# A change to a kernel

A Trainium2 kernel in raw Bass. Each change is traced through the code before it is run; then its result is given, and at the end why.

## The inputs

From the reference program:

~~~python
kernel_name = 'mk_flamingo_gated_d1_seqx_r4_e9f7d0'
~~~

The reference program's inputs, by name, type and shape:

~~~text
x: float32 [4, 512, 256]
ctx_1024: float32 [4, 512, 256]
mask_Bx1xSxS2_ik1: int32 [4, 1, 512, 512]
g_xattn: float32 [1]
g_ffn: float32 [1]
L0_xattn_adj: float32 [512, 512]
L0_xattn_Wq: float32 [256, 256]
L0_xattn_bq: float32 [256]
L0_xattn_Wk: float32 [256, 256]
L0_xattn_bk: float32 [256]
L0_xattn_Wv: float32 [256, 256]
L0_xattn_bv: float32 [256]
L0_xattn_Wo: float32 [256, 256]
L0_xattn_bo: float32 [256]
L0_ffn_gate_w: float32 [8, 256]
L0_ffn_w1: float32 [8, 256, 1024]
L0_ffn_b1: float32 [8, 1024]
L0_ffn_w2: float32 [8, 1024, 256]
L0_ffn_b2: float32 [8, 256]
~~~

## The kernel

This version passes the check below. Parts that the changes do not touch are left out, as marked.

~~~python
from contextlib import ExitStack
import concourse.bass as bass
from concourse import mybir
ALU = mybir.AluOpType
ACT = mybir.ActivationFunctionType
AX = mybir.AxisListType
F32 = mybir.dt.float32
BF16 = mybir.dt.bfloat16
I32 = mybir.dt.int32
ds = bass.ds
P = 128
EPS = 1e-5
SHUT = -1e30
BIG = 3e38
K_PARTS = (3, 3, 2)
PAIRS = sum(K_PARTS)
def build(nc, x, ctx_in, mask, g_xattn, g_ffn, adj, Wq, bq, Wk, bk, Wv, bv, Wo, bo,
          gate_w, w1, b1, w2, b2, out):
    B, S, E = x.shape
    X, _, DFF = w1.shape
    D = P // PAIRS
    H = E // D
    QT = S // P
    EC = E // P
    FC = DFF // P
    TOK = B * S
    NT = TOK // P
    SLOTS = NT + X - 1
    SLOTS_R = SLOTS + SLOTS % 2
    HG = 4
    NG = H // HG
    QH = 2
    GROUPS = QH * NG
    QPG = QT // QH
    TPG = QPG * HG
    TILES = GROUPS * TPG
    HALF = S // QH
    VW = 32
    assert (D, H, E, S) == (16, 16, 256, 512)
    NB = 6
    NS = 3
    NTB = 2
    LT = 4
    LE = 4
    LP = LE + 1
    LO = LP + QT
    LAG = LO + 1
    DVE_COPIES = (1, 4)
    def dve_copies(n):
        return n // 8 * len(DVE_COPIES) + sum(1 for i in range(n % 8) if i in DVE_COPIES)
    def act_copies(n):
        return n - dve_copies(n)
    def before(n, bufs):
        t = n % TILES
        if t >= bufs:
            return n - bufs
        if n < TILES:
            return None
        return n - t - 1 - (TILES - 1 - t) % bufs
    SETUP = 6
    NEXT = 8
    TAIL_A = [(13, "heads", 0), (14, "heads", 1), (17, "turn", 0), (18, "turn", 1), (21, "out", 0),
              (22, "out", 1), (30, "normed", 0), (31, "normed", 1), (35, "gate", (0, 1)), (41, "rank", 0)]
    USES = sorted([(10, "values", 0), (11, "values", 1)] + TAIL_A
# ... lines 65 to 69 left out
    LAST_USES = [u for u in USES if not u[1].startswith("next")]
    NEXT_USES = [(k, w, a) for k, w, a in USES if w.startswith("next")]
    ACT_AT, VE_AT, ACT_QK_AT, VE_QK_AT = 0, 1, 0, 2
    ROW_STEPS = {26: 0, 27: 1, 56: 2, 57: 3}
    SHIFT_STEP, EXP_STEP, PICK_STEP = 36, 35, 38
    STATS_STEP, NORM_STEP = 15, 20
    assert min(USES)[0] >= LAG and max(USES)[0] + 3 < LAG + TILES
    PER = len(USES)
    LAST_SHIFT = len(LAST_USES) - PER
    assert PER % 2 == 0 and len(NEXT_USES) == NEXT
    def at_step(uses, n):
        return [(i, w, a) for i, (k, w, a) in enumerate(uses) if k == n]
    def ready(b, i):
        return b * PER + (SETUP + NEXT + i + 1)
    def free(b, i):
        return b * (PER // 2) + (SETUP + NEXT + i) // 2
    with ExitStack() as st:
        def sb(name, shape, dt=F32):
            return st.enter_context(nc.sbuf_tensor(name, shape, dt))
        def sem(name):
            return st.enter_context(nc.semaphore(name))
# ... lines 91 to 113 left out
        mv = sb("mv", [P, QT, 2])
        rstd = sb("rstd", [P, QT])
        early = prob[:].rearrange("p n s -> p (n s)")
        zrow = early[0:1, 0:2 * E]
        gate_r = early[0:X, 2 * E:3 * E]
        rowsm = early[0:X * FC + 2 * EC, 3 * E:3 * E + P]
        colsm = sb("colsm", [P, X * FC + 4])
        gateT = sb("gateT", [P, EC, X])
        bvb = sb("bvb", [P, E])
# ... lines 123 to 125 left out
        logit = sb("logit", [P, QT, X])
        b1c = colsm[:, 0:X * FC]
        bqc = colsm[:, X * FC:X * FC + EC]
        bkc = colsm[:, X * FC + EC:X * FC + 2 * EC]
        rows = sb("rows", [P, 2, 2 * E])
# ... lines 131 to 135 left out
        hT = adjm[:].rearrange("p t s -> p (t s)").rearrange("p (u c t) -> p u c t", u=2, c=FC)
        xgT = xT[:].rearrange("p k (u t) -> p u k t", u=4)[:, 0:2]
# ... lines 138 to 142 left out
        rstd2 = sb("rstd2", [P, 2])
        ids = sb("ids", [P, B + 1, QT], I32)
        pair = sb("pair", [P, QT, 2], I32)
        posi = sb("posi", [P, QT], I32)
        empty = sb("empty", [P, TOK * X // P, 2], I32)
        slots = sb("slots", [P, SLOTS_R, 2], I32)
        eid = sb("eid", [P, SLOTS_R], I32)
        base_i = sb("base_i", [P, SLOTS_R], I32)
        gidx = sb("gidx", [P, 2], I32)
        sidx = sb("sidx", [P, 2], I32)
        ltri = sb("ltri", [P, P], BF16)
        ones = sb("ones", [P, P], BF16)
        onehot = sb("onehot", [P, QT, X], BF16)
# ... lines 156 to 161 left out
        dead = sb("dead", [P, B + 1])
        iot = sb("iot", [P, SLOTS_R], I32)
        key, place = (sb(n, [P, QT, X]) for n in ("key", "place"))
        mx, sm, em, km, wt, posf = (sb(n, [P, QT]) for n in ("mx", "sm", "em", "km", "wt", "posf"))
# ... lines 166 to 169 left out
        bank = [st.enter_context(nc.psum_tensor(f"bank{i}", [P, 512], F32)) for i in range(8)]
        sc_bank, tr_bank, pv_bank, sp_bank = bank[0:NS], bank[NS:NS + NTB], bank[5], bank[6:8]
        part_d = nc.dram_tensor("part_d", [2, 2, 3, D, H, S], BF16, kind="Internal").ap()
        rows_d = nc.dram_tensor("rows_d", [TOK + 1, 2 * E], F32, kind="Internal").ap()
        slot_d = nc.dram_tensor("slot_d", [X * TOK + P, 2], I32, kind="Internal").ap()
        x_v = x.rearrange("b (t p) e -> b p t e", p=P)
        c_v = ctx_in.rearrange("b (t p) e -> b p t e", p=P)
# ... lines 177 to 181 left out
        (s_wraw, s_small, s_bcast, s_x, s_ctx, s_mask, s_const, s_m, s_stat, s_mv, s_rstd,
         s_xn, s_p0, s_rest, s_p1, s_parts, s_stack, s_adjm, s_penal, s_v, s_score,
         s_xT, s_masked, s_exp, s_trans, s_cact, s_cdve, s_pv, s_osb, s_tg, s_vinit, s_first) = [
            sem(n) for n in (
                "wraw", "small", "bcast", "x", "ctx", "mask", "const", "m", "stat", "mv",
                "rstd", "xn", "p0", "rest", "p1", "parts", "stack", "adjm", "penal", "v",
                "score", "xT", "masked", "exp", "trans", "cact", "cdve", "pv", "osb", "tg", "vinit", "first")]
        s_waited = [sem("waited0"), sem("waited1")]
        s_partd, s_adj, t_x, t_out = ([sem(f"{n}{k}") for k in range(2)]
                                      for n in ("partd", "adj", "t_xres", "t_out"))
        r_fill, f_free = sem("r_fill"), sem("f_free")
        s_eps, t_eps, s_half = sem("eps"), sem("t_eps"), sem("half")
        s_md = [sem("md0"), sem("md1")]
        (t_rinv, t_attn, t_atT, t_x1, t_stat, t_mv, t_rstd, t_row, t_x2T, t_rowfree, r_dve, t_ones) = [
            sem("t_" + n) for n in (
                "rinv", "attn", "atT", "x1", "stat", "mv", "rstd", "row", "x2T", "rowfree", "r_dve", "ones")]
        (r_exp, r_sub, r_oh, r_pair, r_scat, r_free, r_ids, r_init, r_eid, r_w2,
         r_b2, r_mx, r_st, r_wt) = [sem("r_" + n) for n in (
             "exp", "sub", "oh", "pair", "scat", "free", "ids", "init", "eid",
             "w2", "b2", "mx", "st", "wt")]
        r_slots = [sem("r_slots0"), sem("r_slots1")]
        (f_xt, f_xgT, f_h, f_hT, f_y, f_tmp, f_out, f_gi, f_si) = [
            sem("f_" + n) for n in ("xt", "xgT", "h", "hT", "y", "tmp", "out", "gi", "si")]
        f_w1 = [sem("f_w1_0"), sem("f_w1_1")]
        f_row = [sem("f_row0"), sem("f_row1")]
        f_sc = [sem("f_sc0"), sem("f_sc1")]
        block = st.enter_context(nc.Block())
        def wait_apart(eng, s, value):
            eng.wait_ge(s, value)
            eng.sem_inc(s_waited[eng is nc.vector], 1)
        STACKED = 16 * 2 * len(K_PARTS)
        def tile_of(n):
            g, r = divmod(n % TILES, TPG)
            qh, hg = divmod(g, NG)
            q2, j = divmod(r, HG)
            return g, qh * QPG + q2, q2, hg * HG + j, j
        @block.sync
        def _(sp):
# ... lines 220 to 222 left out
            sp.dma_start(cin[:], c_v[0]).then_inc(s_ctx, 16)
            sp.dma_start(rowsm[0:X * FC, :], b1.rearrange("x (c p) -> (x c) p", p=P)).then_inc(s_small, 16)
            sp.dma_start(rowsm[X * FC:X * FC + EC, :], bq.rearrange("(c p) -> c p", p=P)).then_inc(s_small, 16)
            sp.dma_start(rowsm[X * FC + EC:X * FC + 2 * EC, :], bk.rearrange("(c p) -> c p", p=P)).then_inc(s_small, 16)
            sp.dma_start(gate_r, gate_w).then_inc(s_small, 16)
            sp.dma_start(maski[:], m_v[0]).then_inc(s_mask, 16)
            def load_adj(q0, q1):
                sp.dma_start(adjm[:, q0:q1], adj_v[:, q0:q1]).then_inc(s_adj[q0 > 0], 16)
# ... lines 231 to 236 left out
            def part_out(b, par, m, t):
                sp.wait_ge(s_parts, b * 4 + (2 * m + t + 1))
                for a in range(3):
                    sp.dma_start(part_d[par, t, a, :, m * (H // EC):(m + 1) * (H // EC)].rearrange(
                        "o d h s -> (o h) d s"), parts[:, t, m, a]).then_inc(s_partd[t], 16)
            def stack_in(par, t, h0, h1, done):
                at = 0
                for part, n in enumerate(K_PARTS):
                    if t == 0:
                        src = part_d[par, t, part, :, h0:h1].rearrange(
                            "o d h s -> o d (h s)").to_broadcast([n, D, (h1 - h0) * S])
                    else:
                        src = part_d[par, t, 0:n, :, h0:h1].rearrange("o a d h s -> (o a) d (h s)")
                    sp.dma_start(stack[D * at:D * (at + n), par, t, h0:h1].rearrange(
                        "p o h s -> p (o h s)"), src).then_inc(done, 16)
                    at += n
            def stack_parts(b, par):
                for m in range(EC):
                    for t in range(2):
                        part_out(b, par, m, t)
                for t in range(2):
                    sp.wait_ge(s_partd[t], b * 96 + 96)
                    stack_in(par, t, 0, H, s_stack)
            for m in range(EC):
                for t in range(2):
                    part_out(0, ds(0, 1), m, t)
                for t in range(2):
                    sp.wait_ge(s_partd[t], 48 * (m + 1))
                    stack_in(ds(0, 1), t, m * H // EC, (m + 1) * H // EC, (s_first, s_stack)[m])
            def load_xres(t, u):
                sp.dma_start(xres[:, u], xt_v[ds(t, 1)].rearrange("b p e -> p (b e)")).then_inc(t_x[u], 16)
            def tail_pair(b, t, k, nxt):
                for u in range(2):
                    sp.wait_ge(t_x1, b * 4 + k + u + 1)
                    if nxt is not None:
                        load_xres(nxt + u, u)
                for u in range(2):
                    sp.wait_ge(t_row, b * 4 + k + u + 1)
                    sp.dma_start(rows_d[ds((t + u) * P, P), :], rows[:, u]).then_inc(t_out[u], 16)
                for u in range(2):
                    sp.wait_ge(t_out[u], b * 32 + (8 * k + 16))
                    sp.wait_ge(t_x2T, b * 4 + k + u + 1)
                    sp.sem_inc(t_rowfree, 1)
            for u in range(2):
                load_xres(NT - 2 + u, u)
            with sp.Fori(0, B - 1) as b:
                sp.wait_ge(s_p0, b * 4 + 4)
                sp.dma_start(xin[:], x_v[ds(b + 1, 1)].rearrange("b p t e -> p (b t) e")).then_inc(s_x, 16)
                sp.dma_start(cin[:], c_v[ds(b + 1, 1)].rearrange("b p t e -> p (b t) e")).then_inc(s_ctx, 16)
                sp.wait_ge(s_adjm, b * QT + QT)
                sp.dma_start(maski[:], m_v[ds(b + 1, 1)].rearrange("b p t e -> p (b t) e")).then_inc(s_mask, 16)
                tail_pair(b, (b * QT + (NT - 2)) % NT, 0, b * QT)
                sp.wait_ge(s_masked, b * TILES + TILES // 2)
# ... lines 290 to 294 left out
            def load_w2(e):
                sp.dma_start(w2s[:, e], w2[e].rearrange("(c p) f -> p c f", p=P)).then_inc(r_w2, 16)
            last = B - 1
            tail_pair(last, last * QT - 2, 0, last * QT)
            sp.wait_ge(s_score, last * TILES)
            for e in range(X // 2):
                load_w2(e)
            tail_pair(last, last * QT, 2, last * QT + 2)
            sp.wait_ge(s_adjm, B * QT)
            sp.dma_start(b2b, b2.rearrange("(o x) e -> o (x e)", o=1).to_broadcast([P, X * E]).rearrange(
                "p (x e) -> p x e", x=X)).then_inc(r_b2, 16)
            sp.wait_ge(s_score, B * TILES)
            for e in range(X // 2, X):
                load_w2(e)
            tail_pair(B, NT - 2, 0, None)
            sp.wait_ge(r_eid, 1)
            def load_slots(s, u):
                at = sp.value_load(base_i[0:1, ds(s, 1)], min_val=0, max_val=X * TOK)
                sp.dma_start(slots[:, ds(s, 1), :].rearrange("p s a -> p (s a)"),
                             slot_d[ds(at, P), :]).then_inc(r_slots[u], 16)
            def load_w1(s, u):
                e = sp.value_load(eid[0:1, ds(s, 1)], min_val=0, max_val=X - 1)
                sp.dma_start(w1s[:, u], w1_v[ds(e, 1)].rearrange("x p k f -> p (x k) f")).then_inc(f_w1[u], 16)
            sp.wait_ge(r_free, B + 2)
            for u in range(2):
                load_slots(u, u)
            for u in range(2):
                load_w1(u, u)
            with sp.Fori(0, (SLOTS - 3) // 2) as i:
                for u in range(2):
                    sp.wait_ge(f_h, i * (2 * FC) + FC * (u + 1))
                    load_slots(i * 2 + (u + 2), u)
                    load_w1(i * 2 + (u + 2), u)
            sp.wait_ge(f_h, FC * (SLOTS - 2))
            load_slots(SLOTS - 1, 0)
            load_w1(SLOTS - 1, 0)
            for u in range(2):
                sp.wait_ge(f_sc[u], 16 * ((SLOTS + 1 - u) // 2))
        @block.gpsimd
        def _(po):
# ... lines 335 to 348 left out
            def numbers(dst, width, step, base):
                nonlocal n
                po.wait_ge(s_const, n)
                po.iota(iot[:, 0:width], pattern=[[step, width]], base=base,
                        channel_multiplier=0).then_inc(s_const, 1)
                po.wait_ge(s_const, n + 1)
                po.tensor_copy(dst, iot[:, 0:width]).then_inc(s_const, 1)
                n += 2
# ... lines 357 to 366 left out
            po.memset(logit[:], 0.0).then_inc(t_ones, 1)
            po.memset(empty[:, :, 0], TOK).then_inc(r_init, 1)
            po.memset(empty[:, :, 1], 0).then_inc(r_init, 1)
            po.memset(zrow, 0.0).then_inc(r_init, 1)
            po.wait_ge(r_init, 3)
            po.dma_start(slot_d[0:X * TOK].rearrange("(p s) a -> p s a", p=P), empty[:]).then_inc(r_fill, 16)
            po.dma_start(slot_d[X * TOK:], empty[:, 0]).then_inc(r_fill, 16)
            po.dma_start(rows_d[TOK:TOK + 1, :], zrow).then_inc(r_fill, 16)
            def masks(b, q0, q1):
                wait_apart(po, s_adj[q0 > 0], b * 16 + 16)
                for qt in range(q0, q1):
                    mf = maski[:, qt].bitcast(F32)
                    po.tensor_scalar(mf, maski[:, qt], 0.0, SHUT, ALU.is_equal, ALU.mult).then_inc(s_penal, 1)
                    po.wait_ge(s_penal, b * QT + qt + 1)
                    po.tensor_tensor(adjm[:, qt], mf, adjm[:, qt], ALU.add).then_inc(s_adjm, 1)
            def norm(b):
                wait_apart(po, s_mv, b * QT + QT)
                po.tensor_scalar(mv[:, :, 1], mv[:, :, 1], EPS, None, ALU.add).then_inc(s_eps, 1)
                po.wait_ge(s_eps, b + 1)
                po.tensor_tensor(rstd[:], mv[:, :, 1], minus_half[:], ALU.pow).then_inc(s_rstd, 1)
            def split(b, i, t, m, nxt):
                k = 2 * m + t + 1
                wait_apart(po, s_md[i % 2], free(b, i) + 1)
                po.tensor_copy(parts[:, t, m, 1], rest[:]).then_inc(s_p1, 1)
                po.wait_ge(s_p1, nxt * 4 + k)
                po.tensor_tensor(parts[:, t, m, 2], rest[:], parts[:, t, m, 1], ALU.subtract).then_inc(s_parts, 1)
            def splits(b, uses, nxt):
                for i, what, k in uses:
                    if what in ("next q", "next k"):
                        split(b, i, int(what == "next k"), k, nxt)
# ... lines 397 to 401 left out
            def tail_rstd(b, k):
                for u in range(2):
                    wait_apart(po, t_mv, b * 4 + k + u + 1)
                    po.tensor_scalar(mv2[:, u, 1:2], mv2[:, u, 1:2], EPS, None, ALU.add).then_inc(t_eps, 1)
                    po.wait_ge(t_eps, b * 4 + k + u + 1)
                    po.tensor_tensor(rstd2[:, u:u + 1], mv2[:, u, 1:2], minus_half[:, 0:1],
                                     ALU.pow).then_inc(t_rstd, 1)
            def to_slots(b):
                po.tensor_copy(pair[:, :, 0], ids[:, ds(b, 1), :].rearrange("p b t -> p (b t)")).then_inc(r_ids, 1)
                po.wait_ge(r_ids, b + 1)
                po.wait_ge(r_wt, b + 1)
                wait_apart(po, r_pair, b + 1)
                for t in range(QT):
                    po.indirect_dma_start(slot_d, bass.IndirectOffsetOnAxis(ap=posi[:, t:t + 1], axis=0),
                                          pair[:, t], None, bounds_check=X * TOK - 1,
                                          oob_is_err=False).then_inc(r_scat, 16)
                po.wait_ge(r_scat, b * (16 * QT) + 16 * QT)
                po.sem_inc(r_free, 1)
            po.wait_ge(r_fill, 48)
            with po.Fori(0, B - 1) as b:
                norm(b + 1)
                tail_rstd(b, 0)
# ... lines 424 to 431 left out
            tail_rstd(B - 1, 2)
            tail_rstd(B, 0)
            to_slots(B)
            def gather(s, i, u):
                po.wait_ge(r_slots[u], i * 16 + 16)
                po.tensor_copy(gidx[:, u:u + 1], slots[:, ds(s, 1), 0]).then_inc(f_gi, 1)
                wait_apart(po, f_gi, s + 1)
                po.indirect_dma_start(rows[:, u], None, rows_d,
                                      bass.IndirectOffsetOnAxis(ap=gidx[:, u:u + 1], axis=0)
                                      ).then_inc(f_row[u], 16)
            def scatter(s, u):
                po.tensor_copy(sidx[:, u:u + 1], slots[:, ds(s, 1), 0]).then_inc(f_si, 1)
                wait_apart(po, f_si, s + 1)
                po.indirect_dma_start(out_v, bass.IndirectOffsetOnAxis(ap=sidx[:, u:u + 1], axis=0),
                                      orow[:, u], None, bounds_check=TOK - 1,
                                      oob_is_err=False).then_inc(f_sc[u], 16)
            def scattered(i, u):
                po.wait_ge(f_sc[u], i * 16 + 16)
                po.sem_inc(f_free, 1)
            for u in range(2):
                gather(u, 0, u)
            with po.Fori(0, (SLOTS - 3) // 2) as i:
                for u in range(2):
                    po.wait_ge(f_out, i * 2 + u + 1)
                    gather(i * 2 + (u + 2), i + 1, u)
                    scatter(i * 2 + u, u)
                    scattered(i, u)
            for s in range(SLOTS - 3, SLOTS):
                po.wait_ge(f_out, s + 1)
                if s + 2 < SLOTS:
                    gather(s + 2, s // 2 + 1, s % 2)
                scatter(s, s % 2)
                scattered(s // 2, s % 2)
        @block.tensor
        def _(pe):
            def bank_free(b, i):
                k = SETUP + NEXT + i
                if not isinstance(b, int) or b > 0 or k >= 2:
                    pe.wait_ge(s_md[k % 2], free(b, i))
                return sp_bank[k % 2]
# ... lines 472 to 489 left out
            def turn_in(b, i, src, k):
                o = bank_free(b, i)
                for t in range(QT):
                    mm = pe.transpose(o[:, t * P:(t + 1) * P], src[:, t, k * P:(k + 1) * P], ident[:])
                mm.then_inc(s_m, 1)
            def project(b, i, w, src, m, k):
                o = bank_free(b, i) if k == 0 else sp_bank[i % 2]
                mm = pe.matmul(o[:], wT[:, w, k, m * P:(m + 1) * P], src[:, k],
                               start=k == 0, stop=k == EC - 1)
                if k == EC - 1:
                    mm.then_inc(s_m, 1)
# ... lines 501 to 517 left out
            def next_rest(b, i, what, k):
                if what == "next q":
                    project(b, i, 0, xT, k, 1)
                if what == "next k":
                    project(b, i, 1, cT, k, 1)
            def values(b, i, h):
                o = bank_free(b, i)
                for t in range(2):
                    for k in range(EC):
                        mm = pe.matmul(o[:, t * E:(t + 1) * E], cT[:, k, (2 * h + t) * P:(2 * h + t + 1) * P],
                                       wT[:, 2, k], start=k == 0, stop=k == EC - 1)
                mm.then_inc(s_m, 1)
            def tail_use(b, i, what, k):
                if what == "rank":
                    pe.wait_ge(r_oh, b + 1)
                    o = bank_free(b, i)
                    for t in range(QT):
                        pe.matmul(o[:, QT * X:(QT + 1) * X], ones[:], onehot[:, t], start=t == 0,
                                  stop=t == QT - 1)
                    pe.matmul(o[:, 0:QT * X], ltri[:], onehot[:].rearrange("p t x -> p (t x)"), start=True,
                              stop=False)
                    for t in range(QT - 1):
                        for t2 in range(t + 1, QT):
                            mm = pe.matmul(o[:, t2 * X:(t2 + 1) * X], ones[:], onehot[:, t], start=False,
                                           stop=t == QT - 2)
                    mm.then_inc(s_m, 1)
                    return
                if what == "gate":
                    pe.wait_ge(t_x2T, b * 4 + k[-1] + 1)
                    o = bank_free(b, i)
                    for j, kk in enumerate(k):
                        for c in range(EC):
                            mm = pe.matmul(o[:, j * X:(j + 1) * X], x2T[:, kk % 2, c], gateT[:, c],
                                           start=c == 0, stop=c == EC - 1)
                    mm.then_inc(s_m, 1)
                    return
                u = k % 2
                if what == "heads":
                    o = bank_free(b, i)
                    for a in range(NG):
                        mm = pe.transpose(o[:, a * P:(a + 1) * P], o_sb[:, a, int(k < 2), u * P:(u + 1) * P],
                                          ident[:])
                if what == "turn":
                    pe.wait_ge(t_attn, b * 4 + k + 1)
                    o = bank_free(b, i)
                    for c in range(EC):
                        mm = pe.transpose(o[:, c * P:(c + 1) * P], attn[:, u, c * P:(c + 1) * P], ident[:])
                if what == "out":
                    pe.wait_ge(t_atT, b * 4 + k + 1)
                    o = bank_free(b, i)
                    for c in range(EC):
                        mm = pe.matmul(o[:, 0:E], atT[:, u, c], wT[:, 3, c], start=c == 0, stop=c == EC - 1)
                if what == "normed":
                    pe.wait_ge(t_row, b * 4 + k + 1)
                    o = bank_free(b, i)
                    for c in range(EC):
                        mm = pe.transpose(o[:, c * P:(c + 1) * P], rows[:, u, E + c * P:E + (c + 1) * P],
                                          ident[:])
                mm.then_inc(s_m, 1)
            def scores(b, par, n):
                g, qt, q2, h, j = tile_of(n)
                m = n % TILES % NS
                if before(n, NS) is not None:
                    pe.wait_ge(s_masked, b * TILES + (before(n, NS) + 1))
                q = stack[:, par, 0, h, qt * P:(qt + 1) * P].rearrange("p o q -> p (o q)")
                k = stack[:, par, 1, h, :].rearrange("p o q -> p (o q)")
                pe.matmul(sc_bank[m][:], q, k, start=True, stop=True).then_inc(s_score, 1)
            def transposes(b, n):
                pe.wait_ge(s_exp, b * TILES + n + 1)
                if n >= NTB:
                    if (n - NTB) % 8 in DVE_COPIES:
                        pe.wait_ge(s_cdve, b * dve_copies(TILES) + dve_copies(n - NTB + 1))
                    else:
                        pe.wait_ge(s_cact, b * act_copies(TILES) + act_copies(n - NTB + 1))
                for c in range(QT):
                    mm = pe.transpose(tr_bank[n % NTB][:, c * P:(c + 1) * P], prob[:, n % TILES % NB, c * P:(c + 1) * P],
                                      ident[:])
                mm.then_inc(s_trans, 1)
            def weigh(b, g, c):
                if c == 0:
                    pe.wait_ge(s_cact, b * act_copies(TILES) + act_copies(TPG * (g + 1)))
                    pe.wait_ge(s_cdve, b * dve_copies(TILES) + dve_copies(TPG * (g + 1)))
                    pe.wait_ge(s_osb, b * GROUPS + (g + 2))
                hg = g % NG
                for j in range(HG):
                    mm = pe.matmul(pv_bank[32 * j:32 * j + 32, (g % 2) * HALF:(g % 2 + 1) * HALF],
                                   vals[:, c, hg * HG + j, :], pt[:, g % 2, c, j, :],
                                   start=c == 0, stop=c == QT - 1)
                if c == QT - 1:
                    mm.then_inc(s_pv, 1)
            def step(b, n, uses, last=False):
                if n < TILES or not last:
                    if n == 0:
# ... lines 611 to 642 left out
            for n in range(LAG, LO + TILES):
                step(B - 1, n, LAST_USES, True)
            pe.wait_ge(s_osb, B * GROUPS + 2)
            for i, (n, what, k) in enumerate(TAIL_A):
                tail_use(B, i + LAST_SHIFT, what, k)
            def expert(s, i, u):
                e = pe.value_load(eid[0:1, ds(s, 1)], min_val=0, max_val=X - 1)
                pe.wait_ge(f_row[u], i * 16 + 16)
                for k in range(EC):
                    mm = pe.transpose(bank[4 * u][:, k * P:(k + 1) * P], rows[:, u, E + k * P:E + (k + 1) * P],
                                      ident[:])
                mm.then_inc(f_xt, 1)
                pe.wait_ge(f_w1[u], i * 16 + 16)
                pe.wait_ge(f_xgT, s + 1)
                for c in range(FC):
                    o = bank[4 * u + 1 + c // 4][:, (c % 4) * P:(c % 4 + 1) * P]
                    for k in range(EC):
                        mm = pe.matmul(o, w1s[:, u, k, c * P:(c + 1) * P], xgT[:, u, k],
                                       start=k == 0, stop=k == EC - 1)
                    mm.then_inc(f_h, 1)
                for c in range(FC):
                    pe.wait_ge(f_hT, s * FC + c + 1)
                    mm = pe.matmul(bank[4 * u + 3][:, 0:E], hT[:, u, c],
                                   w2s[:, ds(e, 1), c, :].rearrange("p x e -> p (x e)"),
                                   start=c == 0, stop=c == FC - 1)
                mm.then_inc(f_y, 1)
            pe.wait_ge(r_eid, 1)
            pe.wait_ge(r_w2, 16 * X)
            with pe.Fori(0, SLOTS // 2) as i:
                for u in range(2):
                    expert(i * 2 + u, i, u)
            expert(SLOTS - 1, SLOTS // 2, 0)
        @block.scalar
        def _(act):
            for w in range(4):
# ... lines 678 to 680 left out
            act.wait_ge(s_m, 5)
            act.activation(colsm[:], sp_bank[0][:, 0:X * FC + 2 * EC], ACT.Copy).then_inc(s_tg, 1)
            act.wait_ge(s_tg, 1)
            act.activation(bqc, bqc, ACT.Copy, scale=float(D) ** -0.5).then_inc(s_md[0], 1)
# ... lines 685 to 702 left out
            def tail_use(b, i, what, k):
                if what not in ("turn", "normed"):
                    return
                act.wait_ge(s_m, ready(b, i))
                dst, done = (atT, t_atT) if what == "turn" else (x2T, t_x2T)
                act.activation(dst[:, k % 2], sp_bank[i % 2][:, 0:E].rearrange("p (k q) -> p k q", k=EC),
                               ACT.Copy).then_inc(done, 1)
                act.wait_ge(done, b * 4 + k + 1)
                act.sem_inc(s_md[i % 2], 1)
            def route_exp(b):
                act.wait_ge(r_sub, b + 1)
                act.activation(logit[:], logit[:], ACT.Exp).then_inc(r_exp, 1)
            def step(b, n, uses, last=False):
                c = n - LE
                if 0 <= c and (c < TILES or not last) and c % 8 not in DVE_COPIES:
# ... lines 718 to 748 left out
            for n in range(LAG, LO + TILES):
                step(B - 1, n, LAST_USES, True)
            for i, (n, what, k) in enumerate(TAIL_A):
                tail_use(B, i + LAST_SHIFT, what, k)
            route_exp(B)
            def expert(s, i, u):
                e = act.value_load(eid[0:1, ds(s, 1)], min_val=0, max_val=X - 1)
                act.wait_ge(f_xt, s + 1)
                act.activation(xgT[:, u], bank[4 * u][:, 0:E].rearrange("p (k q) -> p k q", k=EC),
                               ACT.Copy).then_inc(f_xgT, 1)
                for c in range(FC):
                    if c % 4 == 0:
                        act.wait_ge(f_h, s * FC + c + 4)
                    act.activation(hT[:, u, c], bank[4 * u + 1 + c // 4][:, (c % 4) * P:(c % 4 + 1) * P],
                                   ACT.Relu, bias=b1c[:, ds(e * FC + c, 1)]).then_inc(f_hT, 1)
            act.wait_ge(r_eid, 1)
            with act.Fori(0, SLOTS // 2) as i:
                for u in range(2):
                    expert(i * 2 + u, i, u)
            expert(SLOTS - 1, SLOTS // 2, 0)
        @block.vector
        def _(ve):
            def norm_stats(b):
                ve.wait_ge(s_x, b * 16 + 16)
                for t in range(QT):
                    ve.bn_stats(stats[:, t], xin[:, t]).then_inc(s_stat, 1)
                for t in range(QT):
                    wait_apart(ve, s_stat, b * QT + t + 1)
                    ve.bn_aggr(mv[:, t], stats[:, t]).then_inc(s_mv, 1)
            def norm(b):
                ve.wait_ge(s_rstd, b + 1)
                for t in range(QT):
                    ve.tensor_scalar(xin[:, t], xin[:, t], mv[:, t, 0:1], rstd[:, t:t + 1],
                                     ALU.subtract, ALU.mult).then_inc(s_xn, 1)
            def next_use(b, i, what, m, nxt):
                if what not in ("next q", "next k"):
                    return
                t = int(what == "next k")
                k = 2 * m + t + 1
                ve.wait_ge(s_p0, nxt * 4 + k)
                if not isinstance(nxt, int) or k > 1:
                    ve.wait_ge(s_parts, nxt * 4 + (k - 1))
                ve.scalar_tensor_tensor(out=rest[:], in0=sp_bank[i % 2][:], scalar=(bqc, bkc)[t][:, m:m + 1],
                                        in1=parts[:, t, m, 0], op0=ALU.add, op1=ALU.subtract
                                        ).then_inc(s_md[i % 2], 1)
            def values(b, i, h):
                ve.wait_ge(s_m, ready(b, i))
                for t in range(2):
                    ins = ve.tensor_tensor(vals[:, 2 * h + t, :, 0:D],
                                           sp_bank[i % 2][:, t * E:(t + 1) * E].rearrange("p (h d) -> p h d", d=D),
                                           bvb[:].rearrange("p (h d) -> p h d", d=D), ALU.add)
                    ins.then_inc((s_rest, s_v)[t], 1)
                ve.wait_ge(s_v, b * 2 + h + 1)
                ve.wait_ge(s_rest, b * 2 + h + 1)
                ve.sem_inc(s_md[i % 2], 1)
            def tail_use(b, i, what, k):
                o = sp_bank[i % 2]
                if what == "heads":
                    u = k % 2
                    o4 = o[:].rearrange("p (h w) -> p h w", w=VW)
                    ve.wait_ge(s_m, ready(b, i))
                    ve.reciprocal(rinv[:, u], o4[:, :, D]).then_inc(t_rinv, 1)
                    ve.wait_ge(t_rinv, b * 4 + k + 1)
                    ve.tensor_tensor(attn[:, u].rearrange("p (h d) -> p h d", d=D), o4[:, :, 0:D],
                                     rinv[:, u].rearrange("p (h o) -> p h o", o=1).to_broadcast([P, H, D]),
                                     ALU.mult).then_inc(t_attn, 1)
                    ve.wait_ge(t_attn, b * 4 + k + 1)
                    ve.sem_inc(s_md[i % 2], 1)
                if what == "out":
                    u = k % 2
                    r = rows[:, u]
                    ve.wait_ge(s_m, ready(b, i))
                    ve.wait_ge(t_x[u], b * 32 + (8 * (k - u) + 16))
                    ve.wait_ge(t_rowfree, b * 4 + k + 1)
                    ve.tensor_tensor(r[:, 0:E], o[:, 0:E], bob[:], ALU.add).then_inc(s_md[i % 2], 1)
                    ve.wait_ge(s_md[i % 2], free(b, i) + 1)
                    ve.scalar_tensor_tensor(out=r[:, 0:E], in0=r[:, 0:E], scalar=tg[:, 0:1], in1=xres[:, u],
                                            op0=ALU.mult, op1=ALU.add).then_inc(t_x1, 1)
                    ve.wait_ge(t_x1, b * 4 + k + 1)
                    ve.bn_stats(st2[:, u], r[:, 0:E]).then_inc(t_stat, 1)
                    wait_apart(ve, t_stat, b * 4 + k + 1)
                    ve.bn_aggr(mv2[:, u], st2[:, u]).then_inc(t_mv, 1)
                if what == "gate":
                    ve.wait_ge(s_m, ready(b, i))
                    t = (k[0] + 2) % 4
                    ve.tensor_copy(logit[:, t:t + len(k), :].rearrange("p t x -> p (t x)"),
                                   o[:, 0:len(k) * X]).then_inc(s_md[i % 2], 1)
                if what == "rank":
                    ve.wait_ge(s_m, ready(b, i))
                    place_tokens(b, i, o)
            def norm_row(b, k):
                u = k % 2
                r = rows[:, u]
                ve.wait_ge(t_rstd, b * 4 + k + 1)
                ve.tensor_scalar(r[:, E:2 * E], r[:, 0:E], mv2[:, u, 0:1], rstd2[:, u:u + 1],
                                 ALU.subtract, ALU.mult).then_inc(t_row, 1)
            def per_tile(ap):
                return ap.rearrange("p (t o) -> p t o", o=1).to_broadcast([P, QT, X])
            def per_expert(ap):
                return ap.rearrange("p (o x) -> p o x", o=1).to_broadcast([P, QT, X])
            ROUTE_LINKS = 9
            class Links:
                k = 0
            def link(ins, b):
                Links.k += 1
                ins.then_inc(r_dve, 1)
                ve.wait_ge(r_dve, b * ROUTE_LINKS + Links.k)
            def route_shift(b, i):
                ve.wait_ge(s_md[i % 2], free(b, i) + 1)
                Links.k = 0
                link(ve.tensor_reduce(mx[:], logit[:], AX.X, ALU.max), b)
                ve.tensor_tensor(logit[:], logit[:], per_tile(mx[:]), ALU.subtract).then_inc(r_sub, 1)
            def route_pick(b):
# ... lines 862 to 871 left out
                link(ve.tensor_tensor(wt[:], wt[:], em[:], ALU.mult), b)
                ve.tensor_scalar(pair[:].bitcast(F32)[:, :, 1], wt[:], tg[:, 1:2], None, ALU.mult).then_inc(r_wt, 1)
            def place_tokens(b, i, o):
                ve.tensor_tensor(place[:], o[:, 0:QT * X].rearrange("p (t x) -> p t x", x=X),
                                 per_expert(region[:]), ALU.add).then_inc(r_mx, 1)
                ve.wait_ge(r_mx, b + 1)
                ve.tensor_tensor(region[:], region[:], o[:, QT * X:(QT + 1) * X], ALU.add).then_inc(s_md[i % 2], 1)
                ve.tensor_tensor(place[:], place[:], onehot[:], ALU.mult).then_inc(r_st, 1)
                ve.wait_ge(r_st, b + 1)
                link(ve.tensor_reduce(posf[:], place[:], AX.X, ALU.add), b)
                assert Links.k == ROUTE_LINKS
                ve.tensor_scalar(posi[:], posf[:], dead[:, ds(b, 1)], None, ALU.add).then_inc(r_pair, 1)
            gate_i = next(i for i, (n, w, k) in enumerate(USES) if w == "gate")
            last_gate_i = next(i for i, (n, w, k) in enumerate(LAST_USES) if w == "gate")
            def step(b, n, uses, last=False):
                c = n - LE
                if 0 <= c and (c < TILES or not last) and c % 8 in DVE_COPIES:
# ... lines 889 to 942 left out
            ve.wait_ge(s_vinit, 2)
            ve.wait_ge(s_const, 19)
            ve.wait_ge(t_ones, 2)
            ve.wait_ge(r_fill, 48)
            ve.sem_inc(t_rowfree, 2)
            ve.sem_inc(r_free, 1)
            ve.sem_inc(s_osb, 2)
            for n in range(LAG):
                step(0, n, USES)
# ... lines 952 to 954 left out
            for n in range(LAG, LO + TILES + 1):
                step(B - 1, n, LAST_USES, True)
            for i, (n, what, k) in enumerate(TAIL_A):
                if what == "normed":
# ... lines 959 to 964 left out
            def then(ins):
                nonlocal done
                done += 1
                ins.then_inc(r_dve, 1)
                ve.wait_ge(r_dve, done)
# ... lines 970 to 985 left out
            then(ve.tensor_reduce(ef[:], cmp_s[:], AX.X, ALU.add))
            then(ve.tensor_scalar(eid[:], ef[:], float(X - 1), None, ALU.min))
            then(ve.tensor_tensor(cmp_s[:], cmp_s[:],
                                  span[:].rearrange("p (o x) -> p o x", o=1).to_broadcast([P, SLOTS_R, X]), ALU.mult))
            then(ve.tensor_reduce(bf[:], cmp_s[:], AX.X, ALU.add))
            then(ve.scalar_tensor_tensor(out=bf[:], in0=slotn[:], scalar=float(P), in1=bf[:], op0=ALU.mult,
                                         op1=ALU.add))
            ve.tensor_scalar(base_i[:], bf[:], float(X * TOK), None, ALU.min).then_inc(r_eid, 1)
            def expert(s, i, u):
                e = ve.value_load(eid[0:1, ds(s, 1)], min_val=0, max_val=X - 1)
                ve.wait_ge(f_y, s + 1)
                ve.wait_ge(r_slots[u], i * 16 + 16)
                ve.tensor_tensor(ytmp[:, u], bank[4 * u + 3][:, 0:E],
                                 b2b[:, ds(e, 1), :].rearrange("p x e -> p (x e)"), ALU.add).then_inc(f_tmp, 1)
                ve.wait_ge(f_tmp, s + 1)
                ve.wait_ge(f_free, s + 1)
                ve.scalar_tensor_tensor(out=orow[:, u], in0=ytmp[:, u],
                                        scalar=slots[:].bitcast(F32)[:, ds(s, 1), 1], in1=rows[:, u, 0:E],
                                        op0=ALU.mult, op1=ALU.add).then_inc(f_out, 1)
            ve.sem_inc(f_free, 2)
            ve.wait_ge(r_eid, 1)
            ve.wait_ge(r_b2, 16)
            with ve.Fori(0, SLOTS // 2) as i:
                for u in range(2):
                    expert(i * 2 + u, i, u)
            expert(SLOTS - 1, SLOTS // 2, 0)
_INS = ["x", "ctx_1024", "mask_Bx1xSxS2_ik1", "g_xattn", "g_ffn", "L0_xattn_adj", "L0_xattn_Wq",
        "L0_xattn_bq", "L0_xattn_Wk", "L0_xattn_bk", "L0_xattn_Wv", "L0_xattn_bv", "L0_xattn_Wo",
        "L0_xattn_bo", "L0_ffn_gate_w", "L0_ffn_w1", "L0_ffn_b1", "L0_ffn_w2", "L0_ffn_b2"]
def kernel(**inputs):
# ... lines 1016 to 1020 left out
    for name in _INS:
        a = np.ascontiguousarray(inputs[name])
        arrays[f"in_{name}"] = a
        args.append(nc.dram_tensor(f"in_{name}", a.shape, mybir.dt.from_np(a.dtype), kind="ExternalInput").ap())
    shape = inputs["x"].shape
    out = nc.dram_tensor("out_y", shape, F32, kind="ExternalOutput").ap()
# ... lines 1027 to 1030 left out
~~~

## The check

Each version is built for the chip and then run in the instruction-level simulator with its race detector on. The run must end, and the outputs must be finite and agree with the reference within bounds. A version can fail by a data race, a semaphore race, a deadlock, NaN or inf, wrong values, a read of memory that it has not written, or a refusal by the build. The simulator fills memory that was never written with NaN and refuses most reads of bytes that still belong to an earlier tile.

## Change 1, to the kernel above

~~~diff
--- before.py
+++ after.py
@@ -114,7 +114,7 @@
         mv = sb("mv", [P, QT, 2])
         rstd = sb("rstd", [P, QT])
         early = prob[:].rearrange("p n s -> p (n s)")
-        zrow = early[0:1, 0:2 * E]
+        zrow = early[0:1, 0:E]
         gate_r = early[0:X, 2 * E:3 * E]
         rowsm = early[0:X * FC + 2 * EC, 3 * E:3 * E + P]
         colsm = sb("colsm", [P, X * FC + 4])
@@ -149,6 +149,7 @@
         eid = sb("eid", [P, SLOTS_R], I32)
         base_i = sb("base_i", [P, SLOTS_R], I32)
         gidx = sb("gidx", [P, 2], I32)
+        xidx = sb("xidx", [P, 2], I32)
         sidx = sb("sidx", [P, 2], I32)
         ltri = sb("ltri", [P, P], BF16)
         ones = sb("ones", [P, P], BF16)
@@ -170,7 +171,8 @@
         bank = [st.enter_context(nc.psum_tensor(f"bank{i}", [P, 512], F32)) for i in range(8)]
         sc_bank, tr_bank, pv_bank, sp_bank = bank[0:NS], bank[NS:NS + NTB], bank[5], bank[6:8]
         part_d = nc.dram_tensor("part_d", [2, 2, 3, D, H, S], BF16, kind="Internal").ap()
-        rows_d = nc.dram_tensor("rows_d", [TOK + 1, 2 * E], F32, kind="Internal").ap()
+        x1_d = nc.dram_tensor("x1_d", [TOK + 1, E], F32, kind="Internal").ap()
+        xn_d = nc.dram_tensor("xn_d", [TOK + 1, E], F32, kind="Internal").ap()
         slot_d = nc.dram_tensor("slot_d", [X * TOK + P, 2], I32, kind="Internal").ap()
         x_v = x.rearrange("b (t p) e -> b p t e", p=P)
         c_v = ctx_in.rearrange("b (t p) e -> b p t e", p=P)
@@ -200,10 +202,11 @@
              "exp", "sub", "oh", "pair", "scat", "free", "ids", "init", "eid",
              "w2", "b2", "mx", "st", "wt")]
         r_slots = [sem("r_slots0"), sem("r_slots1")]
-        (f_xt, f_xgT, f_h, f_hT, f_y, f_tmp, f_out, f_gi, f_si) = [
-            sem("f_" + n) for n in ("xt", "xgT", "h", "hT", "y", "tmp", "out", "gi", "si")]
+        (f_xt, f_xgT, f_h, f_hT, f_y, f_tmp, f_out, f_gi, f_xi, f_si) = [
+            sem("f_" + n) for n in ("xt", "xgT", "h", "hT", "y", "tmp", "out", "gi", "xi", "si")]
         f_w1 = [sem("f_w1_0"), sem("f_w1_1")]
         f_row = [sem("f_row0"), sem("f_row1")]
+        f_x1 = [sem("f_x1_0"), sem("f_x1_1")]
         f_sc = [sem("f_sc0"), sem("f_sc1")]
         block = st.enter_context(nc.Block())
         def wait_apart(eng, s, value):
@@ -272,9 +275,10 @@
                         load_xres(nxt + u, u)
                 for u in range(2):
                     sp.wait_ge(t_row, b * 4 + k + u + 1)
-                    sp.dma_start(rows_d[ds((t + u) * P, P), :], rows[:, u]).then_inc(t_out[u], 16)
+                    sp.dma_start(x1_d[ds((t + u) * P, P), :], rows[:, u, 0:E]).then_inc(t_out[u], 16)
+                    sp.dma_start(xn_d[ds((t + u) * P, P), :], rows[:, u, E:2 * E]).then_inc(t_out[u], 16)
                 for u in range(2):
-                    sp.wait_ge(t_out[u], b * 32 + (8 * k + 16))
+                    sp.wait_ge(t_out[u], b * 64 + (16 * k + 32))
                     sp.wait_ge(t_x2T, b * 4 + k + u + 1)
                     sp.sem_inc(t_rowfree, 1)
             for u in range(2):
@@ -308,26 +312,28 @@
                 load_w2(e)
             tail_pair(B, NT - 2, 0, None)
             sp.wait_ge(r_eid, 1)
-            def load_slots(s, u):
+            def load_slots(s, u, after=None):
                 at = sp.value_load(base_i[0:1, ds(s, 1)], min_val=0, max_val=X * TOK)
+                if after is not None:
+                    sp.wait_ge(f_xt, after)
                 sp.dma_start(slots[:, ds(s, 1), :].rearrange("p s a -> p (s a)"),
                              slot_d[ds(at, P), :]).then_inc(r_slots[u], 16)
-            def load_w1(s, u):
+            def load_w1(s, u, after=None):
                 e = sp.value_load(eid[0:1, ds(s, 1)], min_val=0, max_val=X - 1)
+                if after is not None:
+                    sp.wait_ge(f_h, FC * after)
                 sp.dma_start(w1s[:, u], w1_v[ds(e, 1)].rearrange("x p k f -> p (x k) f")).then_inc(f_w1[u], 16)
+            load_w1(0, 0)
             sp.wait_ge(r_free, B + 2)
             for u in range(2):
                 load_slots(u, u)
-            for u in range(2):
-                load_w1(u, u)
+            load_w1(1, 1)
             with sp.Fori(0, (SLOTS - 3) // 2) as i:
                 for u in range(2):
-                    sp.wait_ge(f_h, i * (2 * FC) + FC * (u + 1))
-                    load_slots(i * 2 + (u + 2), u)
-                    load_w1(i * 2 + (u + 2), u)
-            sp.wait_ge(f_h, FC * (SLOTS - 2))
-            load_slots(SLOTS - 1, 0)
-            load_w1(SLOTS - 1, 0)
+                    load_slots(i * 2 + (u + 2), u, i * 2 + u + 1)
+                    load_w1(i * 2 + (u + 2), u, i * 2 + u + 1)
+            load_slots(SLOTS - 1, 0, SLOTS - 2)
+            load_w1(SLOTS - 1, 0, SLOTS - 2)
             for u in range(2):
                 sp.wait_ge(f_sc[u], 16 * ((SLOTS + 1 - u) // 2))
         @block.gpsimd
@@ -371,7 +377,8 @@
             po.wait_ge(r_init, 3)
             po.dma_start(slot_d[0:X * TOK].rearrange("(p s) a -> p s a", p=P), empty[:]).then_inc(r_fill, 16)
             po.dma_start(slot_d[X * TOK:], empty[:, 0]).then_inc(r_fill, 16)
-            po.dma_start(rows_d[TOK:TOK + 1, :], zrow).then_inc(r_fill, 16)
+            for d in (x1_d, xn_d):
+                po.dma_start(d[TOK:TOK + 1, :], zrow).then_inc(r_fill, 16)
             def masks(b, q0, q1):
                 wait_apart(po, s_adj[q0 > 0], b * 16 + 16)
                 for qt in range(q0, q1):
@@ -417,7 +424,7 @@
                                           oob_is_err=False).then_inc(r_scat, 16)
                 po.wait_ge(r_scat, b * (16 * QT) + 16 * QT)
                 po.sem_inc(r_free, 1)
-            po.wait_ge(r_fill, 48)
+            po.wait_ge(r_fill, 64)
             with po.Fori(0, B - 1) as b:
                 norm(b + 1)
                 tail_rstd(b, 0)
@@ -432,13 +439,19 @@
             tail_rstd(B - 1, 2)
             tail_rstd(B, 0)
             to_slots(B)
-            def gather(s, i, u):
-                po.wait_ge(r_slots[u], i * 16 + 16)
+            def gather_normed(s, i, u):
+                wait_apart(po, r_slots[u], i * 16 + 16)
                 po.tensor_copy(gidx[:, u:u + 1], slots[:, ds(s, 1), 0]).then_inc(f_gi, 1)
                 wait_apart(po, f_gi, s + 1)
-                po.indirect_dma_start(rows[:, u], None, rows_d,
+                po.indirect_dma_start(rows[:, u, E:2 * E], None, xn_d,
                                       bass.IndirectOffsetOnAxis(ap=gidx[:, u:u + 1], axis=0)
                                       ).then_inc(f_row[u], 16)
+            def gather_x(s, i, u):
+                po.tensor_copy(xidx[:, u:u + 1], slots[:, ds(s, 1), 0]).then_inc(f_xi, 1)
+                wait_apart(po, f_xi, s + 1)
+                po.indirect_dma_start(rows[:, u, 0:E], None, x1_d,
+                                      bass.IndirectOffsetOnAxis(ap=xidx[:, u:u + 1], axis=0)
+                                      ).then_inc(f_x1[u], 16)
             def scatter(s, u):
                 po.tensor_copy(sidx[:, u:u + 1], slots[:, ds(s, 1), 0]).then_inc(f_si, 1)
                 wait_apart(po, f_si, s + 1)
@@ -449,17 +462,24 @@
                 po.wait_ge(f_sc[u], i * 16 + 16)
                 po.sem_inc(f_free, 1)
             for u in range(2):
-                gather(u, 0, u)
+                gather_normed(u, 0, u)
+            for u in range(2):
+                gather_x(u, 0, u)
             with po.Fori(0, (SLOTS - 3) // 2) as i:
                 for u in range(2):
-                    po.wait_ge(f_out, i * 2 + u + 1)
-                    gather(i * 2 + (u + 2), i + 1, u)
+                    wait_apart(po, f_xt, i * 2 + u + 1)
+                    gather_normed(i * 2 + (u + 2), i + 1, u)
+                    wait_apart(po, f_out, i * 2 + u + 1)
+                    gather_x(i * 2 + (u + 2), i + 1, u)
                     scatter(i * 2 + u, u)
                     scattered(i, u)
             for s in range(SLOTS - 3, SLOTS):
+                if s + 2 < SLOTS:
+                    po.wait_ge(f_xt, s + 1)
+                    gather_normed(s + 2, s // 2 + 1, s % 2)
                 po.wait_ge(f_out, s + 1)
                 if s + 2 < SLOTS:
-                    gather(s + 2, s // 2 + 1, s % 2)
+                    gather_x(s + 2, s // 2 + 1, s % 2)
                 scatter(s, s % 2)
                 scattered(s // 2, s % 2)
         @block.tensor
@@ -645,13 +665,14 @@
             pe.wait_ge(s_osb, B * GROUPS + 2)
             for i, (n, what, k) in enumerate(TAIL_A):
                 tail_use(B, i + LAST_SHIFT, what, k)
-            def expert(s, i, u):
-                e = pe.value_load(eid[0:1, ds(s, 1)], min_val=0, max_val=X - 1)
+            def turn_rows(i, u):
                 pe.wait_ge(f_row[u], i * 16 + 16)
                 for k in range(EC):
                     mm = pe.transpose(bank[4 * u][:, k * P:(k + 1) * P], rows[:, u, E + k * P:E + (k + 1) * P],
                                       ident[:])
                 mm.then_inc(f_xt, 1)
+            def expert(s, i, u, last=False):
+                e = pe.value_load(eid[0:1, ds(s, 1)], min_val=0, max_val=X - 1)
                 pe.wait_ge(f_w1[u], i * 16 + 16)
                 pe.wait_ge(f_xgT, s + 1)
                 for c in range(FC):
@@ -660,6 +681,9 @@
                         mm = pe.matmul(o, w1s[:, u, k, c * P:(c + 1) * P], xgT[:, u, k],
                                        start=k == 0, stop=k == EC - 1)
                     mm.then_inc(f_h, 1)
+                if not last:
+                    turn_rows(i + u, 1 - u)
+                pe.wait_ge(f_tmp, s + 1)
                 for c in range(FC):
                     pe.wait_ge(f_hT, s * FC + c + 1)
                     mm = pe.matmul(bank[4 * u + 3][:, 0:E], hT[:, u, c],
@@ -668,10 +692,11 @@
                 mm.then_inc(f_y, 1)
             pe.wait_ge(r_eid, 1)
             pe.wait_ge(r_w2, 16 * X)
+            turn_rows(0, 0)
             with pe.Fori(0, SLOTS // 2) as i:
                 for u in range(2):
                     expert(i * 2 + u, i, u)
-            expert(SLOTS - 1, SLOTS // 2, 0)
+            expert(SLOTS - 1, SLOTS // 2, 0, True)
         @block.scalar
         def _(act):
             for w in range(4):
@@ -751,21 +776,25 @@
             for i, (n, what, k) in enumerate(TAIL_A):
                 tail_use(B, i + LAST_SHIFT, what, k)
             route_exp(B)
-            def expert(s, i, u):
-                e = act.value_load(eid[0:1, ds(s, 1)], min_val=0, max_val=X - 1)
+            def turned_rows(s, u):
                 act.wait_ge(f_xt, s + 1)
                 act.activation(xgT[:, u], bank[4 * u][:, 0:E].rearrange("p (k q) -> p k q", k=EC),
                                ACT.Copy).then_inc(f_xgT, 1)
+            def expert(s, i, u, last=False):
+                e = act.value_load(eid[0:1, ds(s, 1)], min_val=0, max_val=X - 1)
                 for c in range(FC):
                     if c % 4 == 0:
                         act.wait_ge(f_h, s * FC + c + 4)
                     act.activation(hT[:, u, c], bank[4 * u + 1 + c // 4][:, (c % 4) * P:(c % 4 + 1) * P],
                                    ACT.Relu, bias=b1c[:, ds(e * FC + c, 1)]).then_inc(f_hT, 1)
+                if not last:
+                    turned_rows(s + 1, 1 - u)
             act.wait_ge(r_eid, 1)
+            turned_rows(0, 0)
             with act.Fori(0, SLOTS // 2) as i:
                 for u in range(2):
                     expert(i * 2 + u, i, u)
-            expert(SLOTS - 1, SLOTS // 2, 0)
+            expert(SLOTS - 1, SLOTS // 2, 0, True)
         @block.vector
         def _(ve):
             def norm_stats(b):
@@ -943,7 +972,7 @@
             ve.wait_ge(s_vinit, 2)
             ve.wait_ge(s_const, 19)
             ve.wait_ge(t_ones, 2)
-            ve.wait_ge(r_fill, 48)
+            ve.wait_ge(r_fill, 64)
             ve.sem_inc(t_rowfree, 2)
             ve.sem_inc(r_free, 1)
             ve.sem_inc(s_osb, 2)
@@ -994,15 +1023,16 @@
             def expert(s, i, u):
                 e = ve.value_load(eid[0:1, ds(s, 1)], min_val=0, max_val=X - 1)
                 ve.wait_ge(f_y, s + 1)
-                ve.wait_ge(r_slots[u], i * 16 + 16)
+                ve.wait_ge(f_x1[u], i * 16 + 16)
                 ve.tensor_tensor(ytmp[:, u], bank[4 * u + 3][:, 0:E],
                                  b2b[:, ds(e, 1), :].rearrange("p x e -> p (x e)"), ALU.add).then_inc(f_tmp, 1)
-                ve.wait_ge(f_tmp, s + 1)
+                ve.wait_ge(f_tmp, s + 3)
                 ve.wait_ge(f_free, s + 1)
                 ve.scalar_tensor_tensor(out=orow[:, u], in0=ytmp[:, u],
                                         scalar=slots[:].bitcast(F32)[:, ds(s, 1), 1], in1=rows[:, u, 0:E],
                                         op0=ALU.mult, op1=ALU.add).then_inc(f_out, 1)
             ve.sem_inc(f_free, 2)
+            ve.sem_inc(f_tmp, 2)
             ve.wait_ge(r_eid, 1)
             ve.wait_ge(r_b2, 16)
             with ve.Fori(0, SLOTS // 2) as i:
~~~

### Trace

1. Hunks in order.
- `zrow` shrinks to `early[0:1, 0:E]`. `xidx` is added, 8 bytes per partition.
- `rows_d` becomes `x1_d` and `xn_d`, each [TOK+1, E].
- Semaphores `f_xi` and `f_x1[0..1]` are added.
- `tail_pair` issues two stores per row tile, with the `t_out` counts doubled.
- SP: `load_slots` waits on `f_xt`, `load_w1` on `f_h`, and `load_w1(0, 0)` moves ahead of the `r_free` wait.
- Pool: a fourth fill, `r_fill` to 64, and the gather split into `gather_normed` and `gather_x`.
- PE: `turn_rows` for slot s+1 sits inside `expert(s)`, with a new `f_tmp` wait.
- ACT: `turned_rows` is moved the same way.
- DVE: `r_slots` wait becomes `f_x1`; `f_tmp` gets a credit of 2 and a wait of `s + 3`.

2. Fills. Two `slot_d` DMAs plus two `zrow` DMAs give 4·16 = 64, and the printed waits in Pool and DVE are both 64. `memset(zrow)` covers E elements and each fill reads E of them. Row TOK exists in both tensors. Some Pool and DVE lines are left out; no further `r_fill` wait is visible.

3. `t_out`. Each u gets 32 per pair, and each b has pairs k=0 and k=2. For b=0 the waits are 32 and 64; for b=1, k=0 the wait is 96. `b * 64 + (16 * k + 32)` gives exactly these, and the final `tail_pair(B, NT - 2, 0, None)` waits for B·64+32. Could the two DMAs in flight on one semaphore satisfy a wait early? The wait is for the full sum of both, and the next pair is issued only afterwards. `t_rowfree` therefore rises after both halves of `rows[:, u]` have been read.

4. `load_w1(0, 0)` before `r_free`. The semaphore signals that Pool's slot scatter has landed. `eid` is written before `base_i`, whose completion raises `r_eid`, and SP waits for `r_eid` first. `w1s` is declared in left-out lines. PE's rank use, ACT's exponential and the row stores all precede the final routing or are waited for by SP. Pool's pending `to_slots(B)` uses `ids`, `pair` and `posi`, which have their own printed allocations. Nothing printed conflicts.

5. SP loop. At i=0, u=0, slot 2 loads after `f_xt >= 1`, its weights after `f_h >= FC`. At i=0, u=1: slot 3, after 2 and 2·FC. Last trip i=(SLOTS-5)/2, u=1 gives slot SLOTS-2 after SLOTS-3. The explicit pair then loads SLOTS-1 after SLOTS-2. `slots[:, s]` is a separate column for each slot, so early loading overwrites no live column. `w1s[:, u]` is reused only after the hidden matmuls of slot s. `FC * after` multiplies with the integer on the left of a loop expression; printed loop code puts the expression on the left, so this form is a small unproved point.

6. Does `r_slots[u]` mix two loads? Load s+2 follows `f_xt >= s+1`. That follows `f_row` for slot s, and its gather was issued after Pool's `r_slots[u]` wait for slot s. Each increment is thus ordered behind the earlier wait. DVE lost its own wait, but `f_x1` comes from a gather issued after Pool's `r_slots` wait, so `slots[:, s, 1]` has landed.

7. `gather_normed(s+2)` overwrites `rows[:, u, E:2E]` after `f_xt >= s+1`, when PE has transposed slot s. The previous use of `gidx[:, u]` is also over, since PE waited for the full `f_row` count. `f_gi` counts gathers in the order 0, 1, 2, so `s + 1` matches. The Trainium skill's DMA page gives only the full completion count as proof that data landed. `f_row` counts 16 per gather of its parity, so the wait `i * 16 + 16` is the full sum.

8. `gather_x(s+2)` overwrites `rows[:, u, 0:E]` after `f_out >= s+1`, when DVE has consumed slot s. DVE had waited for `f_x1`, so `xidx[:, u]` and that semaphore are quiet. `f_xi` goes 1, 2, 3 against waits of `s + 1`. The first gathers follow `r_slots`, issued by SP after every row store was confirmed, so both DRAM tensors are complete and `rows` is free. Source rows and destination are both E elements wide. Pool touches only SBUF and DRAM here.

9. Pool remainder, s = SLOTS-3. `gather_normed(SLOTS-1, (SLOTS-3)/2+1, 0)` waits for 16·(SLOTS-1)/2+16, the full count for the last even slot. At s=SLOTS-2 and SLOTS-1 no gather is issued.

10. PE indices. `expert(2i)` calls `turn_rows(i, 1)`, which is slot 2i+1; `expert(2i+1)` calls `turn_rows(i+1, 0)`, slot 2i+2. The last loop trip turns slot SLOTS-1, and the remaining expert turns none. Is `bank[4 * (1-u)]` free? Its reader was ACT's `turned_rows(s-1)`, which came before `turned_rows(s)`, and PE has waited `f_xgT >= s + 1`. ACT is then reading hidden banks `4u+1` and `4u+2`, different banks from the transpose output.

11. `bank[4u+3]`. The old chain from `f_out` through the gather is gone from `f_row`. In its place, `pe.wait_ge(f_tmp, s + 1)`: with a credit of 2, s=0 and s=1 pass, s=2 needs 3, meaning slot 0 has been read into `ytmp`. At general s, slot s-2 is read. DVE's own `s + 3` equals credit 2 plus s+1 results. This closes the bank reuse and the collision the Trainium skill's PSUM page warns about.

12. ACT. `xgT[:, 1-u]` is rewritten after `f_xt >= s+2`, and PE issues that transpose after the matmuls of slot s-1 which read it. Matmuls complete in program order, as the TensorE page states. `hT[:, u]` is rewritten after `f_h` of slot s, behind the output matmuls of s-2. The hidden banks are free through PE's `f_hT` waits of s-2.

13. `ytmp[:, u]`. Could DVE overwrite it while the slot s-2 result still reads it? `f_x1[u]` for s comes from `gather_x(s)`, issued after `f_out >= s-1`, which orders it. `orow[:, u]` waits for `f_free >= s+1`, meaning scatter s-2 has landed.

14. Deadlock trial. PE in `expert(0)` needs `f_row` of slot 1, prefilled. In `expert(1)` it needs slot 2: Pool needs `f_xt >= 1` (prologue) and SP's load 2, which needs the same. In `expert(2)` it needs slot 3: Pool passes iteration 0 after `f_out >= 1`, which DVE gives from `f_y`, prefilled `f_x1` and `f_free`. At general s, slot s+1 needs Pool past iteration s-2, hence `f_out >= s-1`; `expert(s-2)` is already complete. SP's load of s+1 needs `load_w1(s)`, hence `f_h` of slot s-2, also complete. No cycle forms.

15. Weighing. No printed fault remains. The riskiest new access is the output matmul into `bank[4u+3]` once the gather no longer follows `f_out`; `pe.wait_ge(f_tmp, s + 1)` closes it. Residual risk lies in the unseen `w1s` placement and the left-hand integer multiply. The forecast is a pass.

Verdict before the run: it passes the check (chance of passing: 86 in 100).

### Result

The version passed the check.

## Why change 1 passed

A near version failed with a data race:

~~~text
PsumBankConflict: PSUM bank conflict (core 0): PE WRITE(bank3) and the earlier DVE READ(bank3) both use PSUM bank 3, partitions 0-31, and nothing orders them: the earlier instruction is DVE instruction #973 and engine PE is only synchronized with DVE instructions through #972.
Prior Instruction I-6495 : DVE TensorTensor out=[dt.float32@cT_set+512:[[1024, 128], [1, 256]]] in=[dt.float32@bank3_set:[[512, 128], [1, 256]], dt.float32@maski_set:R[DVE_tmp_6500][[2048, 128], [1, 256]]] op=AluOpType.add  update:S[f_tmp]++1
[cut]
~~~

From that version to this one:

~~~diff
--- before.py
+++ after.py
@@ -684,4 +684,5 @@
                 if not last:
                     turn_rows(i + u, 1 - u)
+                pe.wait_ge(f_tmp, s + 1)
                 for c in range(FC):
                     pe.wait_ge(f_hT, s * FC + c + 1)
@@ -1026,5 +1027,5 @@
                 ve.tensor_tensor(ytmp[:, u], bank[4 * u + 3][:, 0:E],
                                  b2b[:, ds(e, 1), :].rearrange("p x e -> p (x e)"), ALU.add).then_inc(f_tmp, 1)
-                ve.wait_ge(f_tmp, s + 1)
+                ve.wait_ge(f_tmp, s + 3)
                 ve.wait_ge(f_free, s + 1)
                 ve.scalar_tensor_tensor(out=orow[:, u], in0=ytmp[:, u],
@@ -1032,4 +1033,5 @@
                                         op0=ALU.mult, op1=ALU.add).then_inc(f_out, 1)
             ve.sem_inc(f_free, 2)
+            ve.sem_inc(f_tmp, 2)
             ve.wait_ge(r_eid, 1)
             ve.wait_ge(r_b2, 16)
~~~

The easiest break is `bank[4 * u + 3]`: PE's output matmuls for slot s must follow DVE's `ytmp` read for slot s-2. Before the change, PE entered slot s through a gather issued after `f_out`. Now `gather_normed(j + 2)` follows `f_xt >= j+1`, and of `f_out` only the previous trip's wait, value j.

For most slots `turn_rows` for s+1 still restores the order: its gather follows `f_out >= s-1`, so slot s-2 is done. The last expert turns no rows. Slot SLOTS-1 was gathered after `f_out >= SLOTS-3`, which covers only slots up to SLOTS-4, so the DVE read of slot SLOTS-3 in bank 3 is unordered.

The near version's message fits: PE writes bank3, DVE's `tensor_tensor` #973 (update `f_tmp`) reads it, and PE is synchronized only through #972, likely slot SLOTS-4's `f_out` instruction. The message does not name the slot.

`pe.wait_ge(f_tmp, s + 1)` with `ve.sem_inc(f_tmp, 2)` requires s-1 finished reads, hence slot s-2; for the last slot that is SLOTS-3. DVE's own wait becomes `s + 3` to match the credit. That two engines on one bank and quadrant must be ordered is stated by the Trainium skill's PSUM page and by the message.

On a chip. No chip run of this version is shown, and a pass in the simulator leaves that open.

The trace in hindsight. The forecast was right. Step 11 decided it, naming the wait that the near version lacked.

Step 11 is false in "The old chain from `f_out` through the gather is gone from `f_row`". It survives through Pool's queue order: `turn_rows` for s+1 implies `f_out >= s-1`, as step 14 itself counts. Only the last expert, which has no `turn_rows`, reaches just `f_out >= SLOTS-3` and misses slot SLOTS-3.

Step 14 did not test the new `f_tmp` wait for a cycle; the pass settles that, and it settles step 5's doubt over `FC * after`. Step 4 left the placement of `w1s` open, on left-out lines; the checker found no conflict there.

To carry over. When a gather is released by an earlier event than before, recompute what each PSUM bank's reuse still inherits from the old wait, and do it separately for the peeled last slot, where a prefetch call that carried the order may be absent.
